# A change to a kernel

A Trainium2 kernel in raw Bass. Each change is traced through the code before it is run; then its result is given, and at the end why.

## The inputs

From the reference program:

~~~python
kernel_name = 'mk_vit_tower_cls_d1_tok_img4096_r4_cd5f4c'
~~~

The reference program's inputs, by name, type and shape:

~~~text
x: float32 [32, 64, 64, 2]
cls_tok: float32 [1, 1, 1024]
L0_tok_A_abslog: float32 [64, 64]
L0_tok_A_phase: float32 [64, 64]
L0_attn_Wq: float32 [1024, 32, 32]
L0_attn_bq: float32 [32, 32]
L0_attn_Wk: float32 [1024, 32, 8]
L0_attn_bk: float32 [32, 8]
L0_attn_Wv: float32 [1024, 32, 8]
L0_attn_bv: float32 [32, 8]
L0_ffn_W: float32 [1024, 1024]
L0_ffn_bias: float32 [1024]
L0_ffn_A: float32 [16, 16, 1024]
L0_ffn_Bf: float32 [16, 1024, 16]
L0_ffn_coeffs: float32 [16]
L0_ffn_scales: float32 [16]
~~~

## The kernel

This version passes the check below. Parts that the changes do not touch are left out, as marked.

~~~python
from contextlib import ExitStack
import concourse.bass as bass
import numpy as np
from concourse import mybir
ALU = mybir.AluOpType
ACT = mybir.ActivationFunctionType
AX_X = mybir.AxisListType.X
F32 = mybir.dt.float32
F32R = mybir.dt.float32r
P = 128
C, H, N, L = 32, 64, 64, 1024
K = L // P
R, S, B = 4, 4, 8
D, G, J = 32, 8, 4
QK = 2 * G * D
QKV = 3 * G * D
# ... lines 17 to 20 left out
T_B1, T_B2, T_AR, T_AI, T_ALL = 0, 16, 32, 40, 48
Z_B, Z_A, Z_V, Z_ALL = 0, 16, 24, 32
RING = 4
HEAD = 32
LATE = 16
# ... lines 26 to 32 stand in the diff
    before = [m for m in range(n) if BANKS[m] == BANKS[n]]
    return before[-1] if before else None
# ... lines 35 to 38 left out
ROUND = 1.5 * 2.0 ** 23
INV_HI = float(np.floor(2.0 ** 14 / (2 * np.pi)) / 2.0 ** 14)
INV_LO = float(1 / (2 * np.pi) - INV_HI)
TWO_PI = 6.283185
# ... lines 43 to 59 left out
    for i, ((top, top_sign), (low, low_sign)) in enumerate([
            ((1, -1), (0, 1)), ((0, 1), (0, 1)), ((1, 1), (1, 1)), ((0, 1), (1, -1)), ((1, -1), (0, -1))]):
# ... lines 62 to 64 left out
class Chain:
    def __init__(self, eng, sem):
        self.eng, self.sem, self.n, self.past = eng, sem, 0, 0
    def __call__(self, ins):
        self.n += 1
        ins.then_inc(self.sem, 1)
        self.eng.wait_ge(self.sem, self.past + self.n)
    def enter(self, i, per_pass):
        self.past, self.at, self.per_pass = i * per_pass, self.n, per_pass
    def leave(self, passes):
        assert self.n - self.at == self.per_pass, (self.n - self.at, self.per_pass)
        self.n, self.past = self.at + passes * self.per_pass, 0
def tower(nc, x, modes, cls, wq, wkv, bq, bkv, wt, fbias, fa, fb, gates, const, maps, out):
    ctx = ExitStack()
    with ctx:
        sem = lambda name: ctx.enter_context(nc.semaphore(name))
        def sb(name, shape, dt=F32, into=ctx):
            return into.enter_context(nc.sbuf_tensor(name, shape, dt))
# ... lines 83 to 90 left out
        with ExitStack() as under_fl:
            stage = sb("stage", [P, K, L], F32, under_fl)
        fl = sb("fl", [P, K, L], F32R)
        tab = sb("tab", [P, H, T_ALL])
# ... lines 95 to 100 left out
        part = sb("part", [P, 5, P])
        mode, phr = sb("mode", [P, 2, H]), sb("phr", [P, 2, H], F32R)
# ... lines 103 to 114 stand in the diff
            small, z = sb("small", [P, 8, H], F32, early), sb("z", [P, 2, H], F32, early)
            kv_sum, q_sum = sb("kv_sum", [P, 2 * G * D], F32, early), sb("q_sum", [P, G * D], F32, early)
            vv = sb("vv", [P, 2, HEAD, 8], F32, early)
            sb("gap", [P, 128], F32, early)
            mrow = sb("mrow", [N, 2 * L], F32R, early)
            arg, turns = sb("arg", [P, HEAD, Z_ALL], F32, early), sb("turns", [P, HEAD, Z_ALL], F32, early)
            rest, mag = sb("rest", [P, HEAD, Z_ALL], F32, early), sb("mag", [P, HEAD, Z_ALL], F32, early)
# ... lines 122 to 148 left out
        T = ctx.enter_context(nc.psum_tensor("T", [P, L], F32))
        Q = ctx.enter_context(nc.psum_tensor("Q", [P, L], F32))
        HT = ctx.enter_context(nc.psum_tensor("HT", [P, L], F32))
        F = ctx.enter_context(nc.psum_tensor("F", [P, L], F32))
        banks = [T, Q, HT, F]
# ... lines 154 to 158 left out
        GD = G * D
        ph, al = mode[:, 0, :], mode[:, 1, :]
        t_hi = phr[:, 1, :].bitcast(F32)
# ... lines 162 to 168 stand in the diff
            if kind == "w":
                return stage[:, i, :], fh[:, i, :], fl[:, i, :], bank[:, :]
            ks, at = (slice(2 * i, 2 * i + 2), slice(GD, QKV)) if kind == "kv" else (slice(4 * i, 4 * i + 4), slice(0, GD))
            return wsum[:, ks, at], wh[:, ks, at], wl[:, ks, at], bank[:, :].rearrange("p (k n) -> p k n", k=ks.stop - ks.start)
        modes_in, gate_in, a_in, b_in, small_in, maps_in, wkv_in = (
# ... lines 174 to 185 stand in the diff
        seeded, unit_done, unit_hi, unit_lo = (sem(n) for n in ("seeded", "unit_done", "unit_hi", "unit_lo"))
        late_args, late_mags, late_sines, late_exps, late_base, late_mapped, late_copied = (
            sem(n) for n in ("late_args", "late_mags", "late_sines", "late_exps", "late_base", "late_mapped", "late_copied"))
        dve0, pool0 = sem("dve_setup"), sem("pool_setup")
# ... lines 190 to 192 left out
                 c_ready hi2_done lo2_done otok_read var2_ready h2b_ready f0_done f1_done y0_done y_ready
                 y_out filled cls_split cls_added cls_ready cls_product cls_rows cls_out dve_passed sp_passed dve_chain act_chain pool_chain""".split()
# ... lines 195 to 201 stand in the diff
        def one_of(i, *which):
            return isinstance(i, int) and i in which
# ... lines 204 to 220 left out
        with nc.Block() as block:
            @block.sync
            def _(sp):
# ... lines 224 to 249 left out
                def store_cls():
                    wait("cls_rows", 2)
                    sp.dma_start(out[:, 0, :], cls_y[0:C, :]).then_inc(s["cls_out"], 16)
                def weights():
                    for i in range(2):
# ... lines 255 to 266 stand in the diff
                    sp.dma_start(qkv_bias[:, GD:], bkv.partition_broadcast(P)).then_inc(small_in, 16)
                    sp.dma_start(ffn_bias[:, :], fbias.partition_broadcast(P)).then_inc(small_in, 16)
                    load_x(1)
                    for k in range(K):
                        if k >= RING:
                            sp.wait_ge(wq_summed, k - RING + 1)
                        sp.dma_start(ring[:, k % RING, :], wq.rearrange("(a k) n -> a k n", k=K)[:, k, :]).then_inc(wq_in[k % RING], 16)
# ... lines 274 to 289 left out
                sp.wait_ge(s["y_out"], 64 * LAST)
                sp.wait_ge(s["cls_out"], 16)
            @block.gpsimd
            def _(pool):
                g = nc.gpsimd
                link = Chain(pool, s["pool_chain"])
                link0 = Chain(pool, pool0)
                tt0 = lambda o, a, b, op: link0(g.tensor_tensor(o, a, b, op))
                def amplitudes(hs, parts_, tmp, count):
                    heads = hs.stop - hs.start
                    f1, f2 = (fr[:, i, hs].unsqueeze(2).to_broadcast([P, heads, 8]) for i in range(2))
                    v1, v2 = parts_[:, 0, :, :], parts_[:, 1, :, :]
                    for u, (a, b), op in ((u1, (v1, v2), ALU.add), (u2, (v2, v1), ALU.subtract)):
                        tt0(u[:, hs, :], f1, a, ALU.mult)
                        tt0(tmp, f2, b, ALU.mult)
                        g.tensor_tensor(u[:, hs, :], u[:, hs, :], tmp, op).then_inc(u_ready, 1)
                        count += 1
                        pool.wait_ge(u_ready, count)
# ... lines 308 to 316 stand in the diff
                        tt0(kv_sum[:, :], kv_sum[:, :], wsum[:, k, GD:], ALU.add)
                    g.tensor_tensor(kv_sum[:, :], kv_sum[:, :], wsum[:, K - 1, GD:], ALU.add).then_inc(kv_summed, 1)
# ... lines 319 to 325 left out
                    for k in range(2, K - 1):
                        pool.wait_ge(wq_summed, k + 1)
                        tt0(q_sum[:, :], q_sum[:, :], wsum[:, k, 0:GD], ALU.add)
                    pool.wait_ge(wq_summed, K)
                    g.tensor_tensor(q_sum[:, :], q_sum[:, :], wsum[:, K - 1, 0:GD], ALU.add).then_inc(q_summed, 1)
                    pool.wait_ge(v_copied, 1)
# ... lines 332 to 363 stand in the diff
                def term(n):
                    pool.wait_ge(s["x_in"], 32 * n)
                    if later(n, 2):
                        pool.wait_ge(s["powers_ready"], n - 1)
                    g.tensor_tensor(pt[:, :, :, :], xi.unsqueeze(2).to_broadcast([P, R, K, C]),
                                    u2[:, at(n), :].unsqueeze(3).to_broadcast([P, R, K, C]), ALU.mult).then_inc(s["term_ready"], 1)
# ... lines 370 to 373 left out
                def powers_second(n):
                    pool.wait_ge(s["powers_ready"], n)
                    link(g.tensor_tensor(qt, big(n, T_AI), low(n, T_B2), ALU.mult))
                    g.tensor_tensor(qm[:, :, :, :], qm[:, :, :, :], qt, ALU.add).then_inc(s["q_ready"], 1)
                    pool.wait_ge(s["q_ready"], n)
# ... lines 379 to 381 left out
                def queries(n):
# ... lines 383 to 385 left out
                    g.tensor_tensor(QA[:, :, :, :], qkc[:, 0, :, :].unsqueeze(2).to_broadcast([P, B, R, D]),
                                    mask_q.unsqueeze(1).unsqueeze(3).to_broadcast([P, B, R, D]), ALU.mult).then_inc(s["qb_ready"], 1)
                def scale_second(n, tok, var, rs):
# ... lines 389 to 391 left out
                    g.tensor_tensor(t, t, ffn_bias[:, :], ALU.add).then_inc(s["h2b_ready"], 1)
                def start():
# ... lines 394 to 406 left out
                    scale_first(2)
                    queries(2)
# ... lines 409 to 415 stand in the diff
                    attend, load, ahead = parts(i)
                    if ahead:
                        term(i + 2)
                        powers_first(i + 2)
# ... lines 420 to 435 stand in the diff
                a_ = nc.scalar
                link = Chain(act, s["act_chain"])
                def h_transposed(n, w):
                    act.wait_ge(s["tok_done"], n)
                    out_, src = (hw[w][:, :, :].rearrange("p k (r c) -> p r k c", r=R),
# ... lines 441 to 443 left out
                    a_.activation(out_, src, ACT.Copy).then_inc(s["whole_done"], 1)
                    act.wait_ge(s["whole_done"], n)
                    a_.activation(hh[w][:, :, :], hw[w][:, :, :], ACT.Copy).then_inc(s["hi_done"], 1)
                def h_by_token(n, tok):
# ... lines 448 to 450 left out
                    a_.activation(tok[:, :, :].rearrange("p k a -> p (k a)"), HT[:, :], ACT.Copy).then_inc(s["htok_ready"], 1)
# ... lines 452 to 470 left out
                def exponential(n):
                    act.wait_ge(s["sub_done"], n + 1)
                    a_.activation(E[:, :], E[:, :], ACT.Exp, scale=float(D ** -0.5)).then_inc(s["exp_done"], 1)
                def attended_hi(n, w):
                    for q, ks in enumerate(k_halves):
                        act.wait_ge(s["c_ready"], 2 * (n - 1) + (q + 1))
                        a_.activation(hh[w][:, ks, :], hw[w][:, ks, :], ACT.Copy).then_inc(s["hi2_done"], 1)
                def seed(n):
                    src, _, _, bank = unit(n)
                    kind, i = UNITS[n]
                    if kind == "w":
                        act.wait_ge(wt_in[i // 2], 16)
                    elif kind == "kv":
                        act.wait_ge(wkv_in, 16)
                    else:
# ... lines 486 to 495 stand in the diff
                    act.wait_ge(unit_done, n + 1)
                    a_.activation(hi, bank, ACT.Copy).then_inc(unit_hi, 1)
                def mean_high(i):
# ... lines 499 to 572 stand in the diff
                    values(1)
# ... lines 574 to 577 left out
                def step(i, u):
# ... lines 579 to 583 left out
                    if load:
                        h_transposed(i + 1, 1 - u)
# ... lines 586 to 595 stand in the diff
                steps(act, start, step, link, 2 * 6)
            @block.tensor
            def _(pe):
                mm = nc.tensor.matmul
# ... lines 600 to 616 left out
                def h_transposed(n, scored):
# ... lines 618 to 621 left out
                    for r in range(R):
                        m = mm(T[:, 256 * r:256 * r + 256], qm[:, r, :, :].rearrange("p a b -> p (a b)"),
# ... lines 624 to 629 stand in the diff
                def h_by_token(n, w):
                    pe.wait_ge(s["whole_done"], n)
                    pe.wait_ge(s["htok_ready"], n)
# ... lines 633 to 679 left out
                def cls_output(half_):
                    at = slice(512 * half_, 512 * half_ + 512)
# ... lines 682 to 691 left out
                def expert(n):
                    _, k = UNITS[n]
                    pe.wait_ge(seeded, n + 1)
                    for o in range(2):
                        for q in range(2):
                            mm(banks[BANKS[n]][:, 512 * o:512 * o + 512], lora_a[:, q, P * k:P * k + P],
                               lora_b[:, q, 512 * o:512 * o + 512], start=False, stop=False, skip_group_check=True)
                def less_mean(n):
                    kind, _ = UNITS[n]
                    pe.wait_ge(mean_lo, 1 if kind == "w" else 2)
                    pe.wait_ge(seeded, n + 1)
                    for o in range(2):
                        at = {"w": 512 * o, "kv": L, "q": L + 512}[kind]
                        m = mm(banks[BANKS[n]][:, 512 * o:512 * o + 512], neg[:, :], mrow[:, at:at + 512],
                               start=False, stop=True, skip_group_check=True)
                    m.then_inc(unit_done, 1)
                def whole(n):
                    if UNITS[n][0] == "w":
                        expert(n)
# ... lines 711 to 767 stand in the diff
                    queries_keys_lo(1, 1)
# ... lines 769 to 772 left out
                    pe.wait_ge(unit_lo, PROJECTED + 1)
# ... lines 774 to 780 left out
                    attention(1)
# ... lines 782 to 792 stand in the diff
                    m.then_inc(late_mapped, 1)
                def step(i, u):
# ... lines 795 to 800 left out
                    run(second_half(1 - u)[F1_FIRST:F1_SECOND])
# ... lines 802 to 814 stand in the diff
                        pe.wait_ge(s["qk_evac"], i + 1)
# ... lines 816 to 831 left out
            def _(dve):
# ... lines 833 to 850 left out
                def powers_second(n):
                    dve.wait_ge(s["term_ready"], n)
                    signal(v.tensor_tensor(pm[:, :, :, :], pm[:, :, :, :], pt[:, :, :, :], ALU.add), "powers_ready", n)
# ... lines 854 to 918 left out
                def rows(n, w):
                    dve.wait_ge(s["h2b_ready"], n + 1)
                    for half_, (done, name) in enumerate((("f0_done", "y0_done"), ("f1_done", "y_ready"))):
                        at = slice(512 * half_, 512 * half_ + 512)
# ... lines 923 to 926 left out
                def cls_rows():
                    dve.wait_ge(s["h2b_ready"], 1)
                    dve.wait_ge(s["tok_done"], LAST)
                    for half_ in range(2):
                        at = slice(512 * half_, 512 * half_ + 512)
                        dve.wait_ge(s["cls_product"], half_ + 1)
                        v.scalar_tensor_tensor(
                            cls_y[:, at].rearrange("p (a k) -> p a k", k=K), Q[:, at].rearrange("p (a k) -> p a k", k=K), cls_rs2,
                            cls_htok[:, :, 64 * half_:64 * half_ + 64].rearrange("p k a -> p a k"), ALU.mult, ALU.add).then_inc(s["cls_rows"], 1)
                def low(n):
                    _, hi, lo, bank = unit(n)
                    dve.wait_ge(unit_hi, n + 1)
                    v.tensor_tensor(lo, bank, hi.bitcast(F32), ALU.subtract).then_inc(unit_lo, 1)
                def mean_low(i):
                    at = slice(L * i, L * i + L)
                    dve.wait_ge(mean_hi, i + 1)
                    v.tensor_tensor(mrow[32:33, at], F[32:33, :], mrow[32:33, at].bitcast(F32), ALU.subtract).then_inc(mean_lo, 1)
                def sum_wq(k):
# ... lines 945 to 957 stand in the diff
                    signs = ksum[0:N, 0, 0:P]
                    link0(v.memset(signs, 0.0))
                    link0(v.memset(ksum[0:1, 0, 0:P], -1.0 / L))
                    link0(v.memset(ksum[32:33, 0, 0:P], -1.0 / L))
                    v.tensor_copy(neg[:, :], signs).then_inc(neg_ready, 1)
# ... lines 963 to 968 left out
                    tt0(turn_rest[:, :], turn_rest[:, :], t_hi, ALU.subtract)
                    link0(v.scalar_tensor_tensor(turn_rest[:, :], p_hi, INV_LO, turn_rest[:, :], ALU.mult, ALU.add))
                    v.scalar_tensor_tensor(turn_rest[:, :], sm(0), INV_HI + INV_LO, turn_rest[:, :], ALU.mult, ALU.add).then_inc(phases_ready, 1)
# ... lines 972 to 981 stand in the diff
                    link0(v.tensor_scalar(sm(3), sm(2), ROUND, ROUND, ALU.add, ALU.subtract))
                    tt0(sm(2), sm(2), sm(3), ALU.subtract)
# ... lines 984 to 1005 stand in the diff
                    link0(v.tensor_scalar(sm(3), z[:, 0, :], 1.0, None, ALU.subtract))
                    tt0(sm(5), sm(3), al, ALU.mult)
                    tt0(sm(0), im, sm(2), ALU.mult)
                    tt0(sm(5), sm(5), sm(0), ALU.add)
                    v.tensor_tensor(f1, sm(5), sm(4), ALU.mult).then_inc(f_ready, 1)
                    tt0(sm(1), im, al, ALU.mult)
# ... lines 1012 to 1049 stand in the diff
                    queries_keys(1)
                    weights(0)
# ... lines 1052 to 1065 left out
                    variance_second(1, htok[1], var2)
                def step(i, u):
# ... lines 1068 to 1074 stand in the diff
                    if attend:
                        scores(i)
# ... lines 1077 to 1124 left out
        "maps": part_maps(),
# ... lines 1126 to 1133 left out
~~~

## The check

Each version is built for the chip and then run in the instruction-level simulator with its race detector on. The run must end, and the outputs must be finite and agree with the reference within bounds. A version can fail by a data race, a semaphore race, a deadlock, NaN or inf, wrong values, a read of memory that it has not written, or a refusal by the build. The simulator fills memory that was never written with NaN and refuses most reads of bytes that still belong to an earlier tile.

## Change 1, to the kernel above

~~~diff
--- before.py
+++ after.py
@@ -26,7 +26,7 @@
 ROUNDS = (H - HEAD) // LATE
 UNITS = [("w", 0), ("w", 1), ("w", 2), ("w", 3), ("w", 4), ("w", 5), ("kv", 0), ("kv", 1), ("w", 6), ("kv", 2),
          ("kv", 3), ("q", 0), ("q", 1), ("w", 7)]
-BANKS = [0, 1, 2, 0, 1, 2, 0, 1, 3, 2, 0, 1, 2, 3]
+BANKS = [0, 1, 2, 3, 0, 1, 2, 0, 3, 1, 2, 0, 1, 3]
 OPEN = 3
 PROJECTED = 13
 def held_by(n):
@@ -103,12 +103,14 @@
         turn_rest, fr = sb("turn_rest", [P, H]), sb("fr", [P, 2, H])
         gate = sb("gate", [P, 8])
         ones, neg = sb("ones", [P, P]), sb("neg", [N, P], F32R)
-        late_arg, late_turns = sb("late_arg", [P, LATE, Z_ALL]), sb("late_turns", [P, LATE, Z_ALL])
+        late_av, late_vv = sb("late_av", [P, H - HEAD, Z_ALL - Z_A]), sb("late_vv", [P, 3, LATE, 8])
         ident = cst[:, C_ID:C_ID + P]
         perm = cst[:, C_PERM:C_PERM + P]
         mask_v = cst[:, C_MV:C_MV + R]
         mask_q = cst[:, C_MQ:C_MQ + R]
         mask_k = cst[:, C_MK:C_MK + S]
+        with ExitStack() as under_lora:
+            late_arg, late_turns = (sb(n, [P, H - HEAD, Z_ALL], F32, under_lora) for n in ("late_arg", "late_turns"))
         with ExitStack() as early:
             lora_a, lora_b = sb("lora_a", [P, 2, L], F32, early), sb("lora_b", [P, 2, L], F32, early)
             ksum = sb("ksum", [P, 2, L], F32, early)
@@ -162,7 +164,8 @@
         off = cst[:, C_OFF:C_OFF + 1]
         power = lambda heads: cst[:, C_POW:C_POW + Z_ALL].unsqueeze(1).to_broadcast([P, heads, Z_ALL])
         wide = lambda a, hs: a[:, hs].unsqueeze(2).to_broadcast([P, hs.stop - hs.start, Z_ALL])
-        first = slice(0, HEAD)
+        first, second = slice(0, HEAD), slice(HEAD, H)
+        late_heads = lambda r: slice(HEAD + LATE * r, HEAD + LATE * (r + 1))
         def unit(n):
             kind, i = UNITS[n]
             bank = banks[BANKS[n]]
@@ -174,12 +177,12 @@
             sem(n) for n in ("modes_in", "gate_in", "a_in", "b_in", "small_in", "maps_in", "wkv_in"))
         wt_in = [sem(f"wt_in{i}") for i in range(4)]
         wq_in = [sem(f"wq_in{i}") for i in range(RING)]
-        phases_ready, rest_ready, args_ready, mags_ready, z_arg_ready, sines_done, mags_done, base_ready = (
-            sem(n) for n in ("phases_ready", "rest_ready", "args_ready", "mags_ready", "z_arg_ready", "sines_done", "mags_done", "base_ready"))
+        phases_ready, args_ready, mags_ready, z_arg_ready, sines_done, mags_done, base_ready = (
+            sem(n) for n in ("phases_ready", "args_ready", "mags_ready", "z_arg_ready", "sines_done", "mags_done", "base_ready"))
         mapped, v_copied, z_copied, parts_copied, f_ready, u_ready = (
             sem(n) for n in ("mapped", "v_copied", "z_copied", "parts_copied", "f_ready", "u_ready"))
-        gated, lora_scaled, ones_ready, neg_ready, opened = (
-            sem(n) for n in ("gated", "lora_scaled", "ones_ready", "neg_ready", "opened"))
+        gated, lora_summed, lora_shift, lora_scaled, ones_ready, neg_ready, opened = (
+            sem(n) for n in ("gated", "lora_summed", "lora_shift", "lora_scaled", "ones_ready", "neg_ready", "opened"))
         ksum_ready, kv_summed, wq_summed, q_summed, bias_summed = (
             sem(n) for n in ("ksum_ready", "kv_summed", "wq_summed", "q_summed", "bias_summed"))
         mean_done, mean_hi, mean_lo = sem("mean_done"), sem("mean_hi"), sem("mean_lo")
@@ -195,7 +198,7 @@
         s = {n: sem(n) for n in names}
         LAST = GROUPS - 1
         k_halves = [slice(0, K // 2), slice(K // 2, K)]
-        FIRST = 7
+        FIRST = 5
         PASSES = (LAST - 1 - FIRST) // 2
         def later(n, m=1):
             return not isinstance(n, int) or n >= m
@@ -255,12 +258,10 @@
                         sp.dma_start(mode[N * i:N * i + N, :, :], modes).then_inc(modes_in, 16)
                     sp.dma_start(cst[:, :], const).then_inc(modes_in, 16)
                     sp.dma_start(gate[:, 0:4], gates).then_inc(gate_in, 16)
-                    sp.dma_start(lora_a[:, :, :], fa.rearrange("(q p) n -> p q n", p=P)).then_inc(a_in, 16)
-                    sp.dma_start(part[:, :, :], maps).then_inc(maps_in, 16)
-                    sp.dma_start(lora_b[:, :, :], fb.rearrange("(q p) n -> p q n", p=P)).then_inc(b_in, 16)
                     for i in range(4):
                         ks = slice(2 * i, 2 * i + 2)
                         sp.dma_start(stage[:, ks, :], wt.rearrange("(a k) n -> a k n", k=K)[:, ks, :]).then_inc(wt_in[i], 16)
+                    sp.dma_start(part[:, :, :], maps).then_inc(maps_in, 16)
                     sp.dma_start(wsum[:, :, GD:], wkv.rearrange("(a k) n -> a k n", k=K)).then_inc(wkv_in, 16)
                     sp.dma_start(clst[:, :], cls.rearrange("(a k) -> a k", k=K)).then_inc(small_in, 16)
                     sp.dma_start(bq_raw[:, :], bq.partition_broadcast(P)).then_inc(small_in, 16)
@@ -308,9 +309,6 @@
                 def setup():
                     pool.wait_ge(modes_in, 3 * 16)
                     g.tensor_copy(VB[:, :, :, G], mask_v.unsqueeze(1).to_broadcast([P, B * S, R])).then_inc(s["filled"], 1)
-                    g.tensor_tensor(mag[:, :, :], wide(al, first), power(HEAD), ALU.mult).then_inc(mags_ready, 1)
-                    pool.wait_ge(phases_ready, 1)
-                    g.tensor_tensor(rest[:, :, :], wide(turn_rest, first), power(HEAD), ALU.mult).then_inc(rest_ready, 1)
                     pool.wait_ge(wkv_in, 16)
                     tt0(kv_sum[:, :], wsum[:, 0, GD:], wsum[:, 1, GD:], ALU.add)
                     for k in range(2, K - 1):
@@ -332,32 +330,9 @@
                     pool.wait_ge(f_ready, 2)
                     pool.wait_ge(base_ready, 2)
                     amplitudes(first, vv, mag[:, :, 0:8], 0)
-                late_heads = lambda r: slice(HEAD + LATE * r, HEAD + LATE * (r + 1))
-                late_flat = late_turns[:, :, :].rearrange("p h n -> p (h n)")
-                late_parts = late_flat[:, 0:2 * LATE * 8].rearrange("p (i h b) -> p i h b", i=2, h=LATE)
-                late_tmp = late_flat[:, 2 * LATE * 8:3 * LATE * 8].rearrange("p (h b) -> p h b", h=LATE)
-                def late_first(r):
-                    hs = late_heads(r)
-                    t, a, p_ = late_turns[:, :, :], late_arg[:, :, :], power(LATE)
-                    tt0(t, wide(t_hi, hs), p_, ALU.mult)
-                    link0(g.tensor_scalar(a, t, ROUND, ROUND, ALU.add, ALU.subtract))
-                    tt0(t, t, a, ALU.subtract)
-                    tt0(a, wide(turn_rest, hs), p_, ALU.mult)
-                    tt0(t, t, a, ALU.add)
-                    link0(g.tensor_scalar(t, t, off, None, ALU.add))
-                    link0(g.tensor_scalar(a, t, ROUND, ROUND, ALU.add, ALU.subtract))
-                    g.tensor_tensor(a, t, a, ALU.subtract).then_inc(late_args, 1)
-                    pool.wait_ge(late_args, r + 1)
-                    g.tensor_tensor(t, wide(al, hs), p_, ALU.mult).then_inc(late_mags, 1)
-                def late_second(r):
-                    hs = late_heads(r)
-                    pool.wait_ge(late_sines, r + 1)
-                    pool.wait_ge(late_exps, r + 1)
-                    tt0(tab[:, hs, T_B1:T_B2], late_arg[:, :, Z_B:Z_A], late_turns[:, :, Z_B:Z_A], ALU.mult)
-                    g.tensor_tensor(late_arg[:, :, Z_A:], late_arg[:, :, Z_A:], late_turns[:, :, Z_A:], ALU.mult).then_inc(late_base, 1)
                 def late_third(r):
                     pool.wait_ge(late_copied, 3 * (r + 1))
-                    amplitudes(late_heads(r), late_parts, late_tmp, 2 * (r + 1))
+                    amplitudes(late_heads(r), late_vv[:, 0:2, :, :], late_vv[:, 2, :, :], 2 * (r + 1))
                 at = lambda n: bass.ds((n - 1) * R, R)
                 big = lambda n, col: tab[:, at(n), col:col + 8].unsqueeze(3).to_broadcast([P, R, 8, 16])
                 low = lambda n, col: tab[:, at(n), col:col + 16].unsqueeze(2).to_broadcast([P, R, 8, 16])
@@ -409,7 +384,6 @@
                     powers_second(3)
                     scale_second(0, cls_htok, cls_var2, cls_rs2)
                     scale_second(1, htok[1], var2, rs2)
-                    late_first(0)
                 def step(i, u):
                     if not later(i, 2):
                         return
@@ -420,16 +394,12 @@
                     if load:
                         scale_first(i + 1)
                         queries(i + 1)
-                    if one_of(i, 2, 4):
-                        late_second(i // 2 - 1)
                     if ahead:
                         powers_second(i + 2)
                     if attend:
                         scale_second(i, htok[u], var2, rs2)
-                    if one_of(i, 3, 5):
-                        late_third(i // 2 - 1)
-                    if one_of(i, 3):
-                        late_first(1)
+                    if one_of(i, 2, 3):
+                        late_third(i - 2)
                 steps(pool, start, step, link, 2 * 3)
             @block.scalar
             def _(act):
@@ -486,10 +456,10 @@
                         act.wait_ge(wq_summed, K)
                     if held_by(n) is not None:
                         act.wait_ge(unit_lo, held_by(n) + 1)
-                    elif BANKS[n] < OPEN:
+                    if n < OPEN:
                         act.wait_ge(opened, 1)
-                    else:
-                        act.wait_ge(mean_lo, 2)
+                    if banks[BANKS[n]] is F:
+                        act.wait_ge(mean_lo, 1 if n < held_by(PROJECTED) else 2)
                     a_.activation(bank, src, ACT.Copy).then_inc(seeded, 1)
                 def high(n):
                     _, hi, _, bank = unit(n)
@@ -499,74 +469,84 @@
                     act.wait_ge(mean_done, i + 1)
                     a_.activation(mrow[:, L * i:L * i + L], F[0:N, :], ACT.Copy).then_inc(mean_hi, 1)
                 def setup():
-                    act.wait_ge(gated, 1)
+                    act.dma_start(lora_a[:, :, :], fa.rearrange("(q p) n -> p q n", p=P)).then_inc(a_in, 16)
+                    act.dma_start(lora_b[:, :, :], fb.rearrange("(q p) n -> p q n", p=P)).then_inc(b_in, 16)
+                    act.wait_ge(ones_ready, 1)
+                    a_.activation(gate[:, 6:7], ones[:, 0:1], ACT.Exp)
                     act.wait_ge(a_in, 16)
                     for q in range(2):
-                        a_.activation(lora_a[:, q, :], lora_a[:, q, :], ACT.Copy, scale=gate[:, q:q + 1],
-                                      accum_out=gate[:, 4 + q:5 + q]).then_inc(lora_scaled, 1)
+                        a_.activation(lora_a[:, q, :], lora_a[:, q, :], ACT.Copy, accum_out=gate[:, 4 + q:5 + q]).then_inc(lora_summed, 1)
+                    act.wait_ge(gated, 1)
+                    act.wait_ge(lora_shift, 1)
+                    for q in range(2):
+                        a_.activation(lora_a[:, q, :], lora_a[:, q, :], ACT.Identity, scale=gate[:, q:q + 1],
+                                      bias=gate[:, 4 + q:5 + q]).then_inc(lora_scaled, 1)
                     seed(0)
                     act.wait_ge(mags_ready, 1)
+                    a_.activation(mag[:, :, :], mag[:, :, :], ACT.Exp).then_inc(mags_done, 1)
                     a_.activation(small[:, 6, :], al, ACT.Exp).then_inc(mags_done, 1)
-                    a_.activation(mag[:, :, :], mag[:, :, :], ACT.Exp).then_inc(mags_done, 1)
                     seed(1)
+                    seed(2)
+                    act.wait_ge(args_ready, 1)
+                    a_.activation(arg[:, :, :], arg[:, :, :], ACT.Sin, scale=TWO_PI).then_inc(sines_done, 1)
                     act.wait_ge(z_arg_ready, 1)
                     a_.activation(small[:, 7, :], small[:, 7, :], ACT.Sin, scale=TWO_PI).then_inc(sines_done, 1)
-                    act.wait_ge(args_ready, 1)
-                    a_.activation(arg[:, :, :], arg[:, :, :], ACT.Sin, scale=TWO_PI).then_inc(sines_done, 1)
-                    seed(2)
-                    act.wait_ge(mapped, 1)
-                    a_.activation(z[:, :, :], F[:, 512:512 + 2 * H].rearrange("p (i n) -> p i n", i=2), ACT.Copy).then_inc(z_copied, 1)
-                    a_.activation(vv[:, :, :, :], F[:, 0:512].rearrange("p (i h b) -> p i h b", i=2, h=HEAD), ACT.Copy).then_inc(v_copied, 1)
-                    act.wait_ge(mapped, 2)
-                    a_.activation(tab[:, first, T_B2:T_AR], F[:, 0:512].rearrange("p (h b) -> p h b", h=HEAD), ACT.Copy).then_inc(parts_copied, 1)
-                    a_.activation(tab[:, first, T_AR:].rearrange("p h (i a) -> p i h a", i=2),
-                                  F[:, 512:1024].rearrange("p (i h a) -> p i h a", i=2, h=HEAD), ACT.Copy).then_inc(parts_copied, 1)
                     mean_high(0)
+                    seed(3)
                     high(0)
-                    seed(3)
                     high(1)
                     seed(4)
                     high(2)
                     seed(5)
                     high(3)
                     seed(6)
+                    act.wait_ge(mapped, 1)
+                    a_.activation(z[:, :, :], F[:, 512:512 + 2 * H].rearrange("p (i n) -> p i n", i=2), ACT.Copy).then_inc(z_copied, 1)
+                    a_.activation(vv[:, :, :, :], F[:, 0:512].rearrange("p (i h b) -> p i h b", i=2, h=HEAD), ACT.Copy).then_inc(v_copied, 1)
                     high(4)
+                    seed(7)
                     mean_high(1)
-                    seed(7)
+                    high(5)
+                    act.wait_ge(mapped, 2)
+                    a_.activation(tab[:, first, T_B2:T_AR], F[:, 0:512].rearrange("p (h b) -> p h b", h=HEAD), ACT.Copy).then_inc(parts_copied, 1)
+                    a_.activation(tab[:, first, T_AR:].rearrange("p h (i a) -> p i h a", i=2),
+                                  F[:, 512:1024].rearrange("p (i h a) -> p i h a", i=2, h=HEAD), ACT.Copy).then_inc(parts_copied, 1)
                     seed(8)
-                    high(5)
+                    high(6)
                     seed(9)
-                    high(6)
+                    high(7)
                     seed(10)
-                    high(7)
                     seed(11)
                     high(8)
                     high(9)
                     seed(12)
                     high(10)
+                    seed(13)
                     high(11)
                     high(12)
-                    seed(13)
-                def late_waves(r):
-                    act.wait_ge(late_mags, r + 1)
+                def late_waves():
+                    act.wait_ge(late_args, 1)
                     a_.activation(late_arg[:, :, :], late_arg[:, :, :], ACT.Sin, scale=TWO_PI).then_inc(late_sines, 1)
+                    act.wait_ge(late_mags, 1)
                     a_.activation(late_turns[:, :, :], late_turns[:, :, :], ACT.Exp).then_inc(late_exps, 1)
                 def late_parts(r):
-                    hs = slice(HEAD + LATE * r, HEAD + LATE * (r + 1))
+                    hs = late_heads(r)
                     act.wait_ge(late_mapped, r + 1)
-                    a_.activation(late_turns[:, :, :].rearrange("p h n -> p (h n)")[:, 0:256], HT[:, 0:256], ACT.Copy).then_inc(late_copied, 1)
+                    a_.activation(late_vv[:, 0:2, :, :].rearrange("p i h b -> p (i h b)"), HT[:, 0:256], ACT.Copy).then_inc(late_copied, 1)
                     a_.activation(tab[:, hs, T_B2:T_AR], HT[:, 256:512].rearrange("p (h b) -> p h b", h=LATE), ACT.Copy).then_inc(late_copied, 1)
                     a_.activation(tab[:, hs, T_AR:].rearrange("p h (i a) -> p i h a", i=2),
                                   HT[:, 512:768].rearrange("p (i h a) -> p i h a", i=2, h=LATE), ACT.Copy).then_inc(late_copied, 1)
                 def start():
                     setup()
                     h_by_token(0, cls_htok)
+                    high(13)
                     h_transposed(1, 1)
-                    high(13)
                     h_by_token(1, htok[1])
+                    late_waves()
                     keys(0)
                     values(0)
                     exponential(0)
+                    act.wait_ge(late_base, 2)
                     h_transposed(2, 0)
                     h_by_token(2, htok[0])
                     keys(1)
@@ -586,10 +566,8 @@
                         h_by_token(i + 1, htok[1 - u])
                     if attend:
                         attended_hi(i, u)
-                    if one_of(i, 2, 4):
-                        late_waves(i // 2 - 1)
-                    if one_of(i, 3, 5):
-                        late_parts(i // 2 - 1)
+                    if one_of(i, 2, 3):
+                        late_parts(i - 2)
                     if load:
                         keys(i + 1)
                         values(i + 1)
@@ -624,6 +602,7 @@
                                pm[:, r, :, :].rearrange("p k c -> p (k c)"), start=True, stop=True)
                     m.then_inc(s["tok_done"], 1)
                 def cls_by_token():
+                    pe.wait_ge(unit_lo, 11)
                     for k in range(K):
                         m = mm(HT[:, P * k:P * k + P], of_token(clst, k), ident, start=True, stop=True)
                     m.then_inc(s["trans_done"], 1)
@@ -711,57 +690,55 @@
                     less_mean(n)
                 def to_parts(which, src, at):
                     width = int(np.prod(src.shape[1:]))
-                    return mm(F[:, at:at + width], part[:, which, :], src, start=True, stop=True, skip_group_check=True)
+                    return mm(F[:, at:at + width], part[:, which, :], src, start=(at % 512 == 0), stop=True, skip_group_check=True)
                 def setup():
-                    pe.wait_ge(ones_ready, 1)
+                    pe.wait_ge(neg_ready, 1)
                     for bank in banks[:OPEN]:
                         for o in range(2):
-                            m = mm(bank[:, 512 * o:512 * o + 512], ones[:, :], ones[:, 0:1].to_broadcast([P, 512]), start=True, stop=True)
+                            m = mm(bank[:, 512 * o:512 * o + 512], neg[:, :], neg[:, 0:1].to_broadcast([N, 512]), start=True, stop=True)
                     m.then_inc(opened, 1)
                     pe.wait_ge(lora_scaled, 2)
                     pe.wait_ge(b_in, 16)
                     expert(0)
+                    expert(1)
+                    for i in range(2):
+                        pe.wait_ge(ksum_ready, i + 1)
+                        for o in range(2):
+                            m = mm(F[:, 512 * o:512 * o + 512], ones[:, :], ksum[:, i, 512 * o:512 * o + 512], start=(i == 0), stop=(i == 1))
+                    m.then_inc(mean_done, 1)
+                    expert(2)
+                    for n in range(3):
+                        less_mean(n)
+                    whole(3)
+                    whole(4)
                     pe.wait_ge(maps_in, 16)
-                    pe.wait_ge(base_ready, 2)
+                    pe.wait_ge(base_ready, 3)
+                    pe.wait_ge(unit_lo, 4)
                     to_parts(3, arg[:, :, Z_V:], 0)
                     to_parts(4, arg[:, :, Z_V:], 256)
                     to_parts(1, small[:, 7, :], 512)
                     to_parts(2, small[:, 7, :], 512 + H).then_inc(mapped, 1)
-                    expert(1)
+                    whole(5)
                     pe.wait_ge(v_copied, 1)
                     pe.wait_ge(z_copied, 1)
-                    to_parts(0, tab[:, first, T_B1:T_B2], 0)
-                    to_parts(1, arg[:, :, Z_A:Z_V], 512)
-                    to_parts(2, arg[:, :, Z_A:Z_V], 768).then_inc(mapped, 1)
-                    expert(2)
-                    pe.wait_ge(parts_copied, 2)
-                    halves = [slice(0, 512), slice(512, 1024)]
-                    for at in halves:
-                        for q in range(2):
-                            mm(F[:, at], gate[:, 4 + q:5 + q].to_broadcast([P, P]), lora_b[:, q, at], start=(q == 0), stop=False)
-                    for i in range(2):
-                        pe.wait_ge(ksum_ready, i + 1)
-                        for at in halves:
-                            m = mm(F[:, at], ones[:, :], ksum[:, i, at], start=False, stop=(i == 1))
-                    m.then_inc(mean_done, 1)
-                    pe.wait_ge(neg_ready, 1)
-                    for n in range(3):
-                        less_mean(n)
-                    whole(3)
-                    whole(4)
                     pe.wait_ge(kv_summed, 1)
                     mm(F[:, 0:512], ones[:, :], kv_sum[:, :], start=True, stop=True)
                     pe.wait_ge(q_summed, 1)
                     mm(F[:, 512:1024], ones[:, :], q_sum[:, :].unsqueeze(1).to_broadcast([P, 2, GD]), start=True, stop=True).then_inc(mean_done, 1)
-                    for n in range(5, PROJECTED):
+                    whole(6)
+                    whole(7)
+                    to_parts(0, tab[:, first, T_B1:T_B2], 0)
+                    to_parts(1, arg[:, :, Z_A:Z_V], 512)
+                    to_parts(2, arg[:, :, Z_A:Z_V], 768).then_inc(mapped, 1)
+                    for n in range(8, PROJECTED):
                         whole(n)
                 def start():
                     setup()
+                    cls_by_token()
+                    whole(13)
                     pe.wait_ge(unit_lo, PROJECTED)
-                    cls_by_token()
                     cls_projected()
                     h_transposed(1, scored=False)
-                    whole(13)
                     h_by_token(1, 1)
                     queries_keys_hi(1, 1)
                     scores(0)
@@ -782,11 +759,11 @@
                     attention_turned(1)
                     values_second(0)
                 def late_mapped_by(r):
-                    hs = slice(HEAD + LATE * r, HEAD + LATE * (r + 1))
-                    pe.wait_ge(late_base, r + 1)
-                    pe.wait_ge(s["htok_ready"], 2 * r + 5)
-                    low = late_arg[:, :, Z_V:]
-                    high_ = late_arg[:, :, Z_A:Z_V]
+                    hs, mine = late_heads(r), slice(LATE * r, LATE * (r + 1))
+                    pe.wait_ge(late_base, 2)
+                    pe.wait_ge(s["htok_ready"], r + 4)
+                    low = late_av[:, mine, Z_V - Z_A:]
+                    high_ = late_av[:, mine, 0:Z_V - Z_A]
                     for which, src, at in ((3, low, 0), (4, low, 128), (0, tab[:, hs, T_B1:T_B2], 256), (1, high_, 512), (2, high_, 640)):
                         width = int(np.prod(src.shape[1:]))
                         m = mm(HT[:, at:at + width], part[:, which, :], src, start=True, stop=True, skip_group_check=True)
@@ -802,13 +779,13 @@
                     if load:
                         h_transposed(i + 1, scored=True)
                     run(second_half(1 - u)[F1_SECOND:]).then_inc(s["f1_done"], 1)
-                    if one_of(i, 4, 6):
-                        pe.wait_ge(late_copied, 3 * (i // 2 - 1))
+                    if one_of(i, 3, 4):
+                        pe.wait_ge(late_copied, 3 * (i - 2))
                     if load:
                         h_by_token(i + 1, 1 - u)
                         queries_keys_hi(i + 1, 1 - u)
-                        if one_of(i, 3, 5):
-                            late_mapped_by(i // 2 - 1)
+                        if one_of(i, 2, 3):
+                            late_mapped_by(i - 2)
                         queries_keys_lo(i + 1, 1 - u)
                     if attend and not load:
                         pe.wait_ge(s["cls_ready"], 1)
@@ -945,13 +922,12 @@
                     dve.wait_ge(wq_in[k % RING], 16 * (k // RING + 1))
                     v.tensor_reduce(wsum[:, k, 0:GD], ring[:, k % RING, :].rearrange("p (n j) -> p n j", j=J),
                                     AX_X, ALU.add).then_inc(wq_summed, 1)
-                def sum_wt(i):
-                    for m in (2 * i, 2 * i + 1):
-                        dve.wait_ge(wt_in[m], 16)
-                    v.tensor_reduce(ksum[:, i, :], stage[:, 4 * i:4 * i + 4, :].rearrange("p k n -> p n k"), AX_X, ALU.add).then_inc(ksum_ready, 1)
+                link0 = Chain(dve, dve0)
+                tt0 = lambda o, a, b, op: link0(v.tensor_tensor(o, a, b, op))
+                def products(arg_, mag_, hs, av, count):
+                    v.tensor_tensor(tab[:, hs, T_B1:T_B2], arg_[:, :, Z_B:Z_A], mag_[:, :, Z_B:Z_A], ALU.mult).then_inc(count, 1)
+                    v.tensor_tensor(av, arg_[:, :, Z_A:], mag_[:, :, Z_A:], ALU.mult).then_inc(count, 1)
                 def setup():
-                    link0 = Chain(dve, dve0)
-                    tt0 = lambda o, a, b, op: link0(v.tensor_tensor(o, a, b, op))
                     sm = lambda i: small[:, i, :]
                     v.memset(ones[:, :], 1.0).then_inc(ones_ready, 1)
                     link0(v.memset(half[:, :], -0.5))
@@ -972,10 +948,28 @@
                     dve.wait_ge(phases_ready, 1)
                     dve.wait_ge(gate_in, 16)
                     v.tensor_tensor(gate[:, 0:2], gate[:, 0:2], gate[:, 2:4], ALU.mult).then_inc(gated, 1)
+                    v.tensor_tensor(mag[:, :, :], wide(al, first), power(HEAD), ALU.mult).then_inc(mags_ready, 1)
                     t, a = turns[:, :, :], arg[:, :, :]
                     tt0(t, wide(t_hi, first), power(HEAD), ALU.mult)
+                    dve.wait_ge(gated, 1)
+                    dve.wait_ge(lora_summed, 2)
+                    v.scalar_tensor_tensor(gate[:, 4:6], gate[:, 4:6], -1.0 / L, gate[:, 0:2], ALU.mult, ALU.mult).then_inc(lora_shift, 1)
                     link0(v.tensor_scalar(a, t, ROUND, ROUND, ALU.add, ALU.subtract))
+                    dve.wait_ge(wt_in[0], 16)
+                    tt0(ksum[:, 0, :], stage[:, 0, :], stage[:, 1, :], ALU.add)
                     tt0(t, t, a, ALU.subtract)
+                    dve.wait_ge(wt_in[1], 16)
+                    tt0(ksum[:, 0, :], ksum[:, 0, :], stage[:, 2, :], ALU.add)
+                    v.tensor_tensor(ksum[:, 0, :], ksum[:, 0, :], stage[:, 3, :], ALU.add).then_inc(ksum_ready, 1)
+                    tt0(rest[:, :, :], wide(turn_rest, first), power(HEAD), ALU.mult)
+                    link0(v.scalar_tensor_tensor(t, t, off, rest[:, :, :], ALU.add, ALU.add))
+                    dve.wait_ge(wt_in[2], 16)
+                    tt0(ksum[:, 1, :], stage[:, 4, :], stage[:, 5, :], ALU.add)
+                    link0(v.tensor_scalar(a, t, ROUND, ROUND, ALU.add, ALU.subtract))
+                    v.tensor_tensor(a, t, a, ALU.subtract).then_inc(args_ready, 1)
+                    dve.wait_ge(wt_in[3], 16)
+                    tt0(ksum[:, 1, :], ksum[:, 1, :], stage[:, 6, :], ALU.add)
+                    v.tensor_tensor(ksum[:, 1, :], ksum[:, 1, :], stage[:, 7, :], ALU.add).then_inc(ksum_ready, 1)
                     link0(v.tensor_scalar(sm(2), t_hi, ROUND, ROUND, ALU.add, ALU.subtract))
                     tt0(sm(2), t_hi, sm(2), ALU.subtract)
                     tt0(sm(2), sm(2), turn_rest[:, :], ALU.add)
@@ -984,22 +978,32 @@
                     link0(v.tensor_scalar(sm(3), sm(2), off, ROUND, ALU.add, ALU.add))
                     link0(v.tensor_scalar(sm(3), sm(3), ROUND, None, ALU.subtract))
                     v.scalar_tensor_tensor(sm(7), sm(2), off, sm(3), ALU.add, ALU.subtract).then_inc(z_arg_ready, 1)
-                    dve.wait_ge(rest_ready, 1)
-                    link0(v.scalar_tensor_tensor(t, t, off, rest[:, :, :], ALU.add, ALU.add))
-                    link0(v.tensor_scalar(a, t, ROUND, ROUND, ALU.add, ALU.subtract))
-                    v.tensor_tensor(a, t, a, ALU.subtract).then_inc(args_ready, 1)
+                    dve.wait_ge(sines_done, 1)
+                    dve.wait_ge(mags_done, 1)
+                    products(a, mag[:, :, :], first, a[:, :, Z_A:], base_ready)
+                    mean_low(0)
+                    dve.wait_ge(sines_done, 2)
+                    dve.wait_ge(mags_done, 2)
+                    v.tensor_tensor(sm(7), sm(7), sm(6), ALU.mult).then_inc(base_ready, 1)
+                    sum_wq(0)
+                    sum_wq(1)
+                    low(0)
+                    sum_wq(2)
+                    low(1)
+                    sum_wq(3)
+                    low(2)
+                    sum_wq(4)
+                    low(3)
+                    sum_wq(5)
+                    sum_wq(6)
+                    sum_wq(7)
+                    low(4)
                     link0(v.tensor_scalar(sm(2), sm(2), float(2 * np.pi), None, ALU.mult))
                     tt0(sm(4), al, al, ALU.mult)
                     tt0(sm(5), sm(2), sm(2), ALU.mult)
                     tt0(sm(4), sm(4), sm(5), ALU.add)
                     link0(v.reciprocal(sm(4), sm(4)))
                     link0(v.tensor_scalar(sm(4), sm(4), 2.0, None, ALU.mult))
-                    dve.wait_ge(sines_done, 2)
-                    dve.wait_ge(mags_done, 2)
-                    tt0(sm(7), sm(7), sm(6), ALU.mult)
-                    v.tensor_tensor(tab[:, first, T_B1:T_B2], arg[:, :, Z_B:Z_A], mag[:, :, Z_B:Z_A], ALU.mult).then_inc(base_ready, 1)
-                    v.tensor_tensor(arg[:, :, Z_A:], arg[:, :, Z_A:], mag[:, :, Z_A:], ALU.mult).then_inc(base_ready, 1)
-                    sum_wt(0)
                     dve.wait_ge(z_copied, 1)
                     im = z[:, 1, :]
                     f1, f2 = fr[:, 0, :], fr[:, 1, :]
@@ -1012,38 +1016,45 @@
                     tt0(sm(0), sm(3), sm(2), ALU.mult)
                     tt0(sm(1), sm(1), sm(0), ALU.subtract)
                     v.tensor_tensor(f2, sm(1), sm(4), ALU.mult).then_inc(f_ready, 1)
-                    sum_wt(1)
-                    for k in range(3):
-                        sum_wq(k)
-                    mean_low(0)
-                    sum_wq(3)
-                    sum_wq(4)
-                    low(0)
-                    low(1)
-                    sum_wq(5)
-                    low(2)
-                    sum_wq(6)
-                    sum_wq(7)
-                    low(3)
+                    mean_low(1)
                     dve.wait_ge(small_in, 4 * 16)
                     v.tensor_copy(c1h[:, :], clst[:, :]).then_inc(s["cls_split"], 1)
                     dve.wait_ge(s["cls_split"], 1)
                     v.tensor_tensor(c1l[:, :], clst[:, :], c1h[:, :].bitcast(F32), ALU.subtract).then_inc(s["cls_split"], 1)
-                    low(4)
-                    mean_low(1)
                     for n in range(5, PROJECTED):
                         low(n)
+                def late_first():
+                    t, a, p_ = late_turns[:, :, :], late_arg[:, :, :], power(H - HEAD)
+                    dve.wait_ge(unit_done, len(UNITS))
+                    tt0(t, wide(t_hi, second), p_, ALU.mult)
+                    link0(v.tensor_scalar(a, t, ROUND, ROUND, ALU.add, ALU.subtract))
+                    tt0(t, t, a, ALU.subtract)
+                    tt0(a, wide(turn_rest, second), p_, ALU.mult)
+                def late_second():
+                    t, a, p_ = late_turns[:, :, :], late_arg[:, :, :], power(H - HEAD)
+                    link0(v.scalar_tensor_tensor(t, t, off, a, ALU.add, ALU.add))
+                    link0(v.tensor_scalar(a, t, ROUND, ROUND, ALU.add, ALU.subtract))
+                    v.tensor_tensor(a, t, a, ALU.subtract).then_inc(late_args, 1)
+                    dve.wait_ge(late_args, 1)
+                    v.tensor_tensor(t, wide(al, second), p_, ALU.mult).then_inc(late_mags, 1)
+                def late_third():
+                    dve.wait_ge(late_sines, 1)
+                    dve.wait_ge(late_exps, 1)
+                    products(late_arg[:, :, :], late_turns[:, :, :], second, late_av[:, :, :], late_base)
                 def start():
                     setup()
+                    low(13)
                     dve.wait_ge(u_ready, 2)
                     powers_first(1)
+                    powers_second(1)
                     variance_first(0, cls_htok)
-                    powers_second(1)
+                    late_first()
                     queries_keys(0)
+                    late_second()
                     values(0)
                     h_lo(1, 1)
-                    low(13)
                     variance_first(1, htok[1])
+                    late_third()
                     powers_first(2)
                     powers_second(2)
                     scores(0)
@@ -1068,7 +1079,7 @@
                     if not later(i, 2):
                         return
                     attend, load, ahead = parts(i)
-                    if one_of(i, 6):
+                    if one_of(i, 4):
                         dve.wait_ge(u_ready, 2 * (ROUNDS + 1))
                     if later(i, 3):
                         dve.wait_ge(s["y_out"], 64 * (i - 2))
~~~

### Trace

1. Inventory, in diff order.
   - `BANKS` is changed.
   - `late_arg` and `late_turns` grow to 32 heads and move under `lora_a`. `late_av` and `late_vv` are new. `second` and `late_heads` become shared.
   - `rest_ready` goes. `lora_summed` and `lora_shift` come. `FIRST` is 5.
   - The lora DMAs move to the scalar queue.
   - Pool loses mag, rest and the late arithmetic. DVE gains them. Pool keeps `late_third` at i=2,3.
   - `seed` waits change. The ACT, PE and DVE setup orders change. `opened` uses `neg`. `to_parts` uses a conditional start. Late mapping moves to i=2,3. DVE's u wait moves to i=4.

2. Bank holders. The list is [0,1,2,3,0,1,2,0,3,1,2,0,1,3]. `held_by` gives None for 0 to 3, then 4:0, 5:1, 6:2, 7:4, 8:3, 9:5, 10:6, 11:7, 12:9, 13:8. In `seed`, n=3 waits `mean_lo` 1, since 3 < `held_by(13)` = 8. Units 8 and 13 wait for 2. Each successor waits for `unit_lo` of its holder.

3. Bank F over time.
   - Mean 0 writes it with start on i=0, and all bits become set. ACT reads it (`mean_high(0)`), then DVE reads it after `mean_hi`. `seed(3)` follows `mean_lo` 1.
   - `whole(3)` accumulates on set bits. `high(3)` and `low(3)` read. PE then has `pe.wait_ge(unit_lo, 4)` before the first maps.
   - PE waits `v_copied` and `z_copied` before mean 1.
   - Does the second mapping overwrite F before `mean_low(1)` has read it? `whole(6)` contains `less_mean(6)`, which waits `mean_lo` 2 ahead of `to_parts(0, ...)`. That line separates them.
   - `seed(8)` follows ACT's own copies and `mean_lo` 2.

4. Written bits. `start=(at % 512 == 0)` clears a bank at 0 and 512. The pieces at 256, 576 and 768 find clear bits, so they overwrite. After the second mapping the widths are 512 at 0, 256 at 512 and 256 at 768, so every bit is set for units 8 and 13. The PSUM page's rule makes an ACT seed accumulate only then, so the values hold. Banks 0 to 2 get their bits from the `neg` matmuls, 64 rows by 128 columns, written before `neg_ready`. All 128 partitions and both halves are covered.

5. Lora centring. ACT's copy sums each row into `gate[:, 4+q]`. DVE waits `lora_summed` 2 and forms -sum·g/1024. ACT waits `lora_shift`, then computes g·a + bias = g(a − mean). The expert's column mean is zero, so dropping its term from the mean is algebraically right. The in-place read after ACT's own write is ordered through DVE. `gate[:, 6:7]` is a spare column.

6. DVE and ACT counts. `mags_done` 1 is now `mag` and `sines_done` 1 is now `arg`. DVE waits for exactly 1 and 1 before `products`, then 2 and 2 before `sm(7)`. `base_ready` reaches 3, the value PE waits for. Pool's use of `mag` as scratch waits `base_ready` 2, after both products. `ksum` gets four slices per half, each after its `wt_in`. Both halves are summed before any `low` overwrites stage bytes through `fl`.

7. Deadlock walk.
   - `mean_high(0)` needs experts 0 and 1, seeded before it. `seed(3)` needs `mean_low(0)`, which needs sines 1, `mags_done` 1 and `mean_hi` 1.
   - `seed(4)` needs `low(0)`, after `sum_wq(0..1)`. `seed(6)` needs `low(2)`. Mapped 1 needs `low(3)`, preceded by `high(3)`.
   - `seed(7)` needs `low(4)`, whose `high(4)` precedes it. `mean_high(1)` needs `q_summed`, whose eight sums precede `low(4)`.
   - `seed(9)` needs `low(5)`, after `mean_low(1)`. `seed(11)` needs `low(7)`, `seed(12)` needs `low(9)` and `seed(13)` needs `low(8)`; each has its `high` earlier on ACT. No cycle appears.

8. Tail of setup. `cls_by_token` writes HT, bank 2, last held by unit 10, and `pe.wait_ge(unit_lo, 11)` covers it. `whole(13)` then uses F. ACT does `h_by_token(0)` and then `high(13)`; PE issues in the same order. DVE's `low(13)` needs only that. `late_waves` waits for DVE's `late_second`, which sits after `queries_keys(0)`; the lines of `queries_keys` are left out, so any wait there on ACT's later `keys(0)` is unseen.

9. Memory overlay. `late_arg` plus `late_turns` is 2·32·32·4 = 8192 bytes, exactly `lora_a`. DVE waits `unit_done` 14, after the last expert read. Tensors at lines 122 to 148 also lie over `early`, and their order is left out. ACT waits `late_base` 2 just before `h_transposed(2, 0)`, which fits `hw[0]` and `hh[0]` being on those bytes. The printed lines do not settle more.

10. Late mapping. `late_base` reaches 2 once, after both products. At i=2 PE waits `htok_ready` 4, copies 0 to 3; at i=3 it waits 5. HT is reused at i=3 after `late_copied` 3 and at i=4 after 6. `late_av` slices 8: and 0:8 match Z_V and Z_A. Heads 32 and up are needed from n=9, at i=7; DVE waits `u_ready` 6 at i=4, which is below `FIRST` = 5 just as 6 was below 7. The parity of `FIRST` is kept.

11. Is `late_vv` overwritten by ACT at i=3 before Pool's read at i=2 ends? Formerly the round trip through Pool's `late_first(1)` ordered that reuse. Now `late_parts(1)` waits only `late_mapped` 2. Pool's step-2 signals precede `late_third(0)`, but its `term(5)` signal follows it. DVE's `powers_second(5)` waits `term_ready` 5, and ACT's `attended_hi(3)` waits `c_ready` 6 from DVE. Whether DVE places `powers_second(5)` ahead of that `c_ready` stands in left-out lines. This remains open.

12. `parts_copied` loses its PE wait. DVE reaches `powers_second(1)` after `unit_hi` 14, a later ACT instruction; the PSUM page calls ACT's queue strict FIFO. Pool reaches `powers_second` through `powers_ready`. Its own earlier read in `powers_first` is unprinted.

13. Weighing. The bank schedule, bits, counts and centring all hold. The riskiest new access is ACT's second write of `late_vv`, closed if `term_ready` 5 comes before `c_ready` 6; next is the overlay of `late_arg`, guarded by ACT's wait on `late_base` 2. The forecast is a pass, with a data race as the main alternative.

Verdict before the run: it passes the check (chance of passing: 69 in 100).

### Result

The version failed with a data race.

~~~text
RaceCondition: Single-core race (core 0)
WRITE(tab) without proper synchronization with prior op READ(tab) which is Pool instruction #31, but this WRITE is only synchronized with Pool instructions through #23.
Prior Instruction I-426 :  PL TensorTensor out=[dt.float32@qm_set:[[512, 128], [1, 512]]] in=[dt.float32@tab_set+32:[[3072, 128], [48, 4], [1, 8], [0, 16]], dt.float32@tab_set:[[3072, 128], [48, 4], [0, 8], [1, 16]]] op=AluOpType.mult  update:S[pool_chain]++1
Current Instruction I-782 : ACT Activation out=[dt.float32@tab_set+32:[[3072, 128], [8, 2], [48, 32], [1, 8]]] in=[dt.float32@F_set+512:[[1024, 128], [1, 512]], 0, 1, 0] func=ActivationFunctionType.Copy  update:S[parts_copied]++1
~~~

## Trying a fix

Pool instruction #31 reads `tab` at offset 32 (`T_AR`) and offset 0 for four heads into `qm`, likely in `powers_first(1)`. ACT's `parts_copied` copy I-782 writes `T_AR` without knowing Pool beyond #23. Formerly PE's `parts_copied` 2 wait preceded mean 0, `mean_low(0)` preceded `sum_wq(3)`, and Pool's `q_sum` needed all eight sums. Change 1 removed that chain: mapping 2 now follows `q_summed`, while `amplitudes` needs only the first mapping. Step 12 left this read open. Pool must wait for both copies; the end of its `setup` covers all its later `tab` reads and delays no earlier signal. Step 11's `late_vv` reuse lacks a direct order likewise: `late_parts(1)` must wait until `late_third(0)` has read it, which `u_ready` 4 says.

~~~diff
--- before.py
+++ after.py
@@ -331,4 +331,5 @@
                     pool.wait_ge(base_ready, 2)
                     amplitudes(first, vv, mag[:, :, 0:8], 0)
+                    pool.wait_ge(parts_copied, 2)
                 def late_third(r):
                     pool.wait_ge(late_copied, 3 * (r + 1))
@@ -533,4 +534,5 @@
                     hs = late_heads(r)
                     act.wait_ge(late_mapped, r + 1)
+                    act.wait_ge(u_ready, 2 * (r + 1))
                     a_.activation(late_vv[:, 0:2, :, :].rearrange("p i h b -> p (i h b)"), HT[:, 0:256], ACT.Copy).then_inc(late_copied, 1)
                     a_.activation(tab[:, hs, T_B2:T_AR], HT[:, 256:512].rearrange("p (h b) -> p h b", h=LATE), ACT.Copy).then_inc(late_copied, 1)
~~~

Pool's `tab` reads now follow both ACT copies, whose inputs need Pool only up to `q_summed`, already issued. `u_ready` is 2 before `late_parts(0)` and 4 before `late_parts(1)`; its next increments need `late_copied`, so neither wait races or closes a printed cycle. The remaining risk is a second fault hidden by the first, most likely in the `late_arg` overlay or in left-out step order. A pass is more likely than not. Chance of passing: 77 in 100.

The patched version failed with a data race.

~~~text
RaceCondition: Single-core race (core 0)
WRITE(F) without proper synchronization with prior op READ(F) which is Activation instruction #30, but this WRITE is only synchronized with Activation instructions through #28.
Prior Instruction I-782 : ACT Activation wait:S[mapped]>=2 out=[dt.float32@tab_set+16:[[3072, 128], [48, 32], [1, 16]]] in=[dt.float32@F_set:[[1024, 128], [1, 512]], 0, 1, 0] func=ActivationFunctionType.Copy  update:S[parts_copied]++1
Current Instruction I-787 : ACT Activation wait:S[mean_lo]>=2 out=[dt.float32@F_set:[[1024, 128], [1, 1024]]] in=[dt.float32@stage_set+6144:[[8192, 128], [1, 1024]], 0, 1, 0] func=ActivationFunctionType.Copy  update:S[seeded]++1
~~~

### A second try, on top of the first

The first cause was right: Pool's `tab` read is no longer reported, and a second fault that it hid now shows. ACT instruction #30, I-782, reads columns 0 to 511 of `F` into `tab`; I-787 is `seed(8)`, which writes all 1024 columns of `F`. Its wait `mean_lo` 2 covers ACT only through #28, because `mean_high(1)` precedes both `parts_copied` copies. Before change 1 both copies preceded mean 0, so `mean_lo` covered them; the new ACT order lost that, and step 3 took program order as enough. ACT has to wait for its own copies' completion, `parts_copied` 2, which also covers the other copy's read of 512 to 1023. `seed(3)` and `seed(13)` are covered by `mean_lo` 1 and `unit_lo` 9, so `seed(8)` alone needs it.

~~~diff
--- before.py
+++ after.py
@@ -513,4 +513,5 @@
                     a_.activation(tab[:, first, T_AR:].rearrange("p h (i a) -> p i h a", i=2),
                                   F[:, 512:1024].rearrange("p (i h a) -> p i h a", i=2, h=HEAD), ACT.Copy).then_inc(parts_copied, 1)
+                    act.wait_ge(parts_copied, 2)
                     seed(8)
                     high(6)
~~~

`seed(8)` now follows the completion of both reads of `F`. The two copies stand directly before it on ACT and each raises `parts_copied` once, so 2 is reached without any other engine and the wait adds no deadlock or counting race. What may still fail is an access after setup that these races hid: the `late_arg` overlay, or a lost order in the first steps that rests on left-out lines. Chance of passing: 76 in 100.

The patched version passed the check.

The run confirms that `pool.wait_ge(parts_copied, 2)` and ACT's wait before `seed(8)` together cure both reported races; it was not run on a chip. The `u_ready` wait, never tested alone, rests on left-out lines. "`late_parts(1)` must wait" is unproven: step 11 only left the pair open. The wait before `seed(8)` orders ACT after its own earlier reads; ACT's queue is strict FIFO, and no run shows a chip letting that write overtake them, so this wait may only satisfy the check. Pool's wait could instead stand just before its first `tab` read.

## Why change 1 failed

The deciding rule comes from the overview page of the Trainium skill: engines run independently and meet only through semaphores. What protected Pool before was a detour through the mean and `wq_summed`. On a chip Pool could read stale `tab` bytes; that was not run.

The second fault needs its own rule: the check orders an ACT compute instruction after an earlier one of its own engine only through a completion signal that is waited for or an explicit drain. `mean_lo` used to bring that proof back to ACT.

The trace in hindsight. Step 12 went wrong. It saw that "`parts_copied` loses its PE wait", cleared Pool's `powers_second`, then left Pool's "own earlier read in `powers_first`" without a verdict. Step 13 ranked `late_vv` and the overlay above it. No printed wait in Pool's setup reached `parts_copied`, and `big` and `low` show that Pool reads `tab`.

Step 3 named the second fault's pair and passed it: "`seed(8)` follows ACT's own copies and `mean_lo` 2". It did not ask whether that `mean_lo` was raised after the copies or before them. Step 13 then said that the bank schedule holds, which under the check it did not. Step 7 checked the reordering only for cycles.

Step 11's `late_vv` suspicion was left open. The patched version adds a wait there, so its pass does not show that the wait was needed.

To carry over. When a reordering removes the only printed wait on a semaphore, list every engine that touches the bytes it guards, the writer's own included, and find, for each, the chain that now starts after the guarded access. A chain that ran through another stage's signals, here the mean and `wq_summed`, is lost when that stage moves ahead of the guarded access.
